# A change to a kernel

A Trainium2 kernel in raw Bass. Each change is traced through the code before it is run; then its result is given, and at the end why.

## The inputs

From the reference program:

~~~python
kernel_name = 'mk_perceiver_d4_seqx_r4_4fa2cb'
~~~

The reference program's inputs, by name, type and shape:

~~~text
x: float32 [2, 256, 256]
ctx_1024: float32 [2, 4096, 256]
mask_BxS2_ik0: int32 [2, 4096]
L0_xattn_q_w: float32 [256, 256]
L0_xattn_q_b: float32 [256]
L0_xattn_k_w: float32 [256, 256]
L0_xattn_k_b: float32 [256]
L0_xattn_v_w: float32 [256, 256]
L0_xattn_v_b: float32 [256]
L0_attn_w_down_q: float32 [128, 256]
L0_attn_w_down_kv: float32 [128, 256]
L0_attn_w_up_q: float32 [1024, 128]
L0_attn_w_up_k: float32 [1024, 128]
L0_attn_w_up_v: float32 [1024, 128]
L0_attn_w_out: float32 [256, 1024]
L0_attn_ln_scale: float32 [256]
L0_attn_ln_bias: float32 [256]
L0_ffn_w1: float32 [1024, 256]
L0_ffn_conv_w: float32 [1024, 1, 3]
L0_ffn_conv_b: float32 [1024]
L0_ffn_w2: float32 [256, 1024]
L1_xattn_Wq: float32 [256, 256]
L1_xattn_Wk: float32 [256, 256]
L1_xattn_Wv: float32 [256, 256]
L1_xattn_Wo: float32 [256, 256]
L1_attn_Wq: float32 [256, 256]
L1_attn_Wk: float32 [256, 256]
L1_attn_Wv: float32 [256, 256]
L1_attn_Wu: float32 [256, 256]
L1_attn_bu: float32 [256]
L1_ffn_gate_w: float32 [256, 16]
L1_ffn_gate_b: float32 [16]
L1_ffn_shared_wg: float32 [256, 128]
L1_ffn_shared_wu: float32 [256, 128]
L1_ffn_shared_wd: float32 [128, 256]
L1_ffn_experts_wg: float32 [16, 256, 128]
L1_ffn_experts_wu: float32 [16, 256, 128]
L1_ffn_experts_wd: float32 [16, 128, 256]
L2_attn_norm_w: float32 [256]
L2_attn_Wq: float32 [256, 1024]
L2_attn_Wkv: float32 [256, 2048]
L2_attn_Wout: float32 [1024, 256]
L2_attn_Wg: float32 [256, 16]
L2_ffn_W_r: float32 [256, 256]
L2_ffn_W_k: float32 [256, 256]
L2_ffn_W_v: float32 [256, 256]
L2_ffn_mu_r: float32 [256]
L2_ffn_mu_k: float32 [256]
L3_xattn_Wq: float32 [256, 256]
L3_xattn_Wk: float32 [256, 256]
L3_xattn_Wv: float32 [256, 256]
L3_xattn_Wp: float32 [256, 256]
L3_xattn_focusing_factor: float32 []
L3_attn_Wqkv: float32 [256, 768]
L3_attn_bqkv: float32 [768]
L3_attn_Wout: float32 [256, 256]
L3_attn_bout: float32 [256]
L3_ffn_wqkv: float32 [2, 256, 1536]
L3_ffn_q_scale: float32 [2, 64]
L3_ffn_k_scale: float32 [2, 64]
L3_ffn_wo: float32 [2, 512, 256]
L3_ffn_ln_g: float32 [2, 256]
L3_ffn_ln_b: float32 [2, 256]
L3_ffn_w1: float32 [2, 256, 1364]
L3_ffn_b1: float32 [2, 1364]
L3_ffn_w2: float32 [2, 682, 256]
L3_ffn_b2: float32 [2, 256]
~~~

## The kernel

This version passes the check below. Parts that the changes do not touch are left out, as marked.

~~~python
from contextlib import ExitStack
import numpy as np
import concourse.bass as bass
from concourse import mybir
F = mybir.dt.float32
R32 = mybir.dt.float32r
BF = mybir.dt.bfloat16
I32 = mybir.dt.int32
ALU = mybir.AluOpType
ACT = mybir.ActivationFunctionType
AX = mybir.AxisListType.X
BIG = float(2.0 ** 100)
# ... lines 13 to 18 stand in the diff
        self.serial = False
    def wait(self, *tokens):
        if self.serial and self.n > self.seen.get(id(self), 0):
            self.eng.wait_ge(self.sem, self.n)
            self.seen[id(self)] = self.n
        for t in tokens:
            if t is None:
                continue
            if isinstance(t, list):
                self.wait(*t)
                continue
            sem, key, value = t
            if self.seen.get(key, 0) < value:
                self.eng.wait_ge(sem, value)
                self.seen[key] = value
    def done(self, ins):
        self.n += 1
        ins.then_inc(self.sem, 1)
        return (self.sem, id(self), self.n)
    def last(self):
        return (self.sem, id(self), self.n) if self.n else None
class Queue:
    def __init__(self, engine, sems):
        self.engine, self.sems, self.count, self.i = engine, sems, [0] * len(sems), 0
    def go(self, out, src, *waits):
        i = self.i
        self.i = (i + 1) % len(self.sems)
        if self.count[i]:
            self.engine.wait((self.sems[i], (id(self), i), self.count[i]))
        self.engine.wait(*waits)
        self.count[i] += 16
        self.engine.eng.dma_start(out, src).then_inc(self.sems[i], 16)
        return (self.sems[i], (id(self), i), self.count[i])
class Slot:
    def __init__(self, ap):
        self.ap, self.free = ap, []
class Ring:
    def __init__(self, aps):
        self.slots, self.i = [Slot(a) for a in aps], 0
    def take(self):
        s = self.slots[self.i]
        self.i = (self.i + 1) % len(self.slots)
        return s
def build(nc, D, out, stage=12):
    ctx = ExitStack()
    with ctx:
        def sb(name, shape, dt=F):
            return ctx.enter_context(nc.sbuf_tensor(name, shape, dt))
        def sem(name):
            return ctx.enter_context(nc.semaphore(name))
        PE = Engine(nc.tensor, sem("s_pe"))
        DV = Engine(nc.vector, sem("s_dve"))
        AC = Engine(nc.scalar, sem("s_act"))
        PO = Engine(nc.gpsimd, sem("s_pool"))
        SP = Engine(nc.sync, sem("s_sp"))
        PO.serial = True
        Q = Queue(SP, [sem(f"s_d{i}") for i in range(100)])
        def now():
            return [PE.last(), DV.last(), AC.last(), PO.last()]
        def mm(o, l, r, *w, start=True, stop=True, inc=None, cols=False):
            PE.wait(*w)
            i = nc.tensor.matmul(o, l, r, start=start, stop=stop, skip_group_check=cols)
            return PE.done(i) if (stop if inc is None else inc) else None
        def tr(o, x, ident, *w):
            PE.wait(*w)
            return PE.done(nc.tensor.transpose(o, x, ident))
        def act(o, x, f, *w, **k):
            AC.wait(*w)
            return AC.done(nc.scalar.activation(o, x, f, **k))
        def ts(o, x, a, b, op0, op1, *w, E=DV, **k):
            E.wait(*w)
            if b is None:
                return E.done(E.eng.tensor_scalar(o, x, a, None, op0, **k))
            return E.done(E.eng.tensor_scalar(o, x, a, b, op0, op1, **k))
        def tt(o, x, y, op, *w, E=DV):
            E.wait(*w)
            return E.done(E.eng.tensor_tensor(o, x, y, op))
        def stt(o, x, s, y, op0, op1, *w, **k):
            DV.wait(*w)
            return DV.done(nc.vector.scalar_tensor_tensor(out=o, in0=x, scalar=s, in1=y, op0=op0, op1=op1, **k))
        def red(o, x, op, *w, **k):
            DV.wait(*w)
            return DV.done(nc.vector.tensor_reduce(o, x, AX, op, **k))
        def cp(o, x, *w, E=DV):
            E.wait(*w)
            if E is AC:
                return E.done(nc.scalar.activation(o, x, ACT.Copy))
            if E is PO:
                return E.done(nc.gpsimd.tensor_scalar(o, x, 1.0, None, ALU.mult))
            return E.done(E.eng.tensor_copy(o, x))
        def rec(o, x, *w):
            DV.wait(*w)
            return DV.done(nc.vector.reciprocal(o, x))
        def fill(o, v, *w, E=PO):
            E.wait(*w)
            return E.done(E.eng.memset(o, v))
        def rsqrt(o, x, c, op, *w):
            a = ts(o, x, c, None, op, None, *w)
            a = act(o, o, ACT.Sqrt, a)
            return rec(o, o, a)
        X = sb("X", [128, NT, 256])
        XN = sb("XN", [128, NT, 256])
# ... lines 121 to 127 stand in the diff
        sel = sb("sel", [128, 17])
        hm8 = sb("hm8", [128, 8])
        bmask = sb("bmask", [128, 2, 256])
        onesf = sb("onesf", [128, 128])
        XR0 = sb("XR0", [128, 1])
        st = sb("st", [128, NT, 6])
        mv = sb("mv", [128, NT, 2])
        rs = sb("rs", [128, NT])
        sm = sb("sm", [128, 256])
        PS = ctx.enter_context(nc.psum_tensor("PS", [128, 8, 512], F))
        banks = Ring([PS[:, i, :] for i in range(8)])
# ... lines 139 to 145 left out
        def wload(t, at, name, kt, n, *w, rows=None):
            v = wview(t, at, kt * n, (kt, n))
            src = D[name] if rows is None else rows
# ... lines 149 to 159 left out
        PE.wait(*cst)
        def layernorm(src, eps, *w, dst=None, E2=PO):
            dst = XN if dst is None else dst
# ... lines 163 to 172 left out
        def turn(src, toks, dst, evac=None, n=2, *w):
# ... lines 174 to 190 left out
        def tokp(lhs, kt, t, Wt, c0, n, toks, bank=None, at=0):
# ... lines 192 to 196 left out
        def selfattn(units, P, Pn, PT, rsum):
# ... lines 198 to 201 left out
            def first(i):
                u = units[i]
                b = banks.take()
                for q in range(2):
                    o = b.ap[:, q * 256:(q + 1) * 256]
                    s = True
                    if u["mask"] is not None:
                        mm(o, idb[:, :], msk[:, u["mask"], q * 256:(q + 1) * 256], b.free, start=True, stop=False)
                        s = False
                    k = mm(o, u["q"][:, q * 128:(q + 1) * 128], u["k"], u["w"], b.free, start=s, stop=True)
                j = i % 4
                nm = rsum[:, j * 8:j * 8 + 2]
                m = red(nm, b.ap.rearrange("p (a b) -> p a b", a=2), ALU.max, k, u_free.get(j), negate=True)
                p = ringP.take()
                ss = rsum[:, j * 8 + 2:j * 8 + 4]
                for q in range(2):
                    e = act(p.ap[:, q * 256:(q + 1) * 256], b.ap[:, q * 256:(q + 1) * 256], ACT.Exp, m, p.free,
                            bias=nm[:, q:q + 1], scale=1.0, accum_out=ss[:, q:q + 1])
                b.free = [e, m]
                r = rec(rsum[:, j * 8 + 4:j * 8 + 6], ss, e)
                rr = rsum[:, j * 8 + 4:j * 8 + 6]
                if u["gate"] is not None:
                    r = tt(rr, rr, u["gate"], ALU.mult, r)
# ... lines 225 to 231 stand in the diff
            def second(i):
                pn, z = S1.pop(i)
                b = banks.take()
                for k in range(2):
                    for q in range(2):
                        t = tr(b.ap[:, k * 256 + q * 128:k * 256 + (q + 1) * 128],
                               pn.ap[:, q * 256 + k * 128:q * 256 + (k + 1) * 128], idf[:, :], z, b.free)
                pn.free = [t]
                pt = ringT.take()
                c = cp(pt.ap, b.ap, t, pt.free, E=(DV, AC)[i % 2])
                b.free = [c]
                S2[i] = (pt, c)
            def third(i):
                pt, c = S2.pop(i)
                pt.free = [units[i]["pv"](pt.ap, c)]
# ... lines 247 to 254 left out
        def add_out(src, kt, Wt, toks, extra=None, dst=None):
            dst = X if dst is None else dst
# ... lines 257 to 273 left out
        m1 = ts(mrow[0:64, 128:256], mf[0:64, :], -BIG, None, ALU.mult, None, m1a)
# ... lines 275 to 281 left out
        b.free = [e]
# ... lines 283 to 287 left out
        b.free = [t_any]
        def load_l0x(*w):
# ... lines 290 to 293 left out
            return dict(q=q[0], k=k[0], v=v[0], tok=[q[1], k[1], v[1]] + c, qb=sm[:, 0:2], kb=sm[:, 2:4])
        def load_l1x(*w):
            r = {}
            tok = []
            for i, n in enumerate("qkvo"):
                r[n], t = wload(WB, 512 * i, "L1x_" + n, 2, 256, *w)
                tok.append(t)
            r["tok"] = tok
            return r
        def crossattn(W, lay, xn_tok):
            start = now() + [xn_tok]
            o = 0
            def part(n, dt=F):
                nonlocal o
# ... lines 308 to 335 stand in the diff
                    e = ts(q32[:, m, :], b.ap, W["qb"][:, m:m + 1], 0.25, ALU.add, ALU.mult, k, W["tok"])
                else:
                    for bb in range(2):
                        e = ts(q32[:, m, bb * 256:(bb + 1) * 256], b.ap[:, bb * 256:(bb + 1) * 256],
                               anyk[:, bb:bb + 1], 0.25, ALU.mult, ALU.mult, k, t_any)
                b.free = [e]
                h = cp(qp[0][:, m, :], q32[:, m, :], e)
                r = tt(qr[:, m, :], q32[:, m, :], qp[0][:, m, :], ALU.subtract, h)
                l = cp(qp[1][:, m, :], qr[:, m, :], r)
                l2 = tt(qp[2][:, m, :], qr[:, m, :], qp[1][:, m, :], ALU.subtract, l)
# ... lines 346 to 571 stand in the diff
        def load_l0a(*w):
            r, tok = {}, []
            at = 0
            for n, kt, m in (("dq", 2, 128), ("dkv", 2, 128), ("uq", 1, 1024), ("uqs", 1, 1024), ("uk", 1, 1024),
                             ("uks", 1, 1024), ("uv", 1, 1024), ("o", 8, 256), ("C", 1, 512), ("S", 1, 512)):
                r[n], t = wload(WB, at, "L0a_" + n, kt, m, *w)
                at += kt * m
# ... lines 579 to 585 left out
        tvb = Q.go(vbt, D["L0x_vb"].rearrange("(a n) -> a n", a=1).to_broadcast([128, 256]))
        if "fake0" in D:
            e = Q.go(X[:, :, :], D["fake0"].rearrange("(t p) n -> p t n", p=128), now(), ht)
            cp(XR0[:, :], X[:, 0, 0:1], e)
# ... lines 590 to 607 left out
        def heads64(k2, base):
            QZ = wview(WK, 0, 8192, (16, 512))
            return QZ
        QZ = wview(WK, 0, 8192, (16, 512))
# ... lines 612 to 619 left out
        XR = wview(WK, 30208, 1024, (4, 256))
# ... lines 621 to 629 left out
        W = WL0a
# ... lines 631 to 634 left out
        ht = turn(XR, ln2, HT, affine(g_, b_, W["tok"]))
# ... lines 636 to 641 left out
        def rope(n, ns, src, m, dsts, sc):
# ... lines 643 to 645 left out
            e1 = stt(u.ap, b.ap, sc, W["C"][:, 0, :], ALU.mult, ALU.mult, k, u.free, W["tok"])
            e2 = stt(v.ap, b2.ap, sc, W["S"][:, 0, :], ALU.mult, ALU.mult, k2, v.free)
# ... lines 648 to 656 left out
        def vproj(lhs, kt, Wv, c0, toks, dst=None, n=1024):
# ... lines 658 to 666 left out
        def attn64(nh, wts, mask, gate=None, gtok=None, OTv=None):
            OTv = OT if OTv is None else OTv
            units, held = [], {}
            for bb in range(2):
                for h in range(nh):
                    def pv(PTap, c, bb=bb, h=h):
# ... lines 673 to 702 left out
        XQ = wview(WK, 5120, 1024, (4, 256))
# ... lines 704 to 742 left out
        ht = turn(XQ, xq, HT)
# ... lines 744 to 799 left out
        ht = turn(XN, ln, HT)
        W = WL1x
# ... lines 802 to 830 left out
        ht = turn(XN, ln, HT)
# ... lines 832 to 835 left out
        def attn16(Wq, Wk, Wv, toks, sc, mask, qb=None, kb=None, vb=None):
# ... lines 837 to 888 left out
        W = WL1a
        PO.wait(*s3)
        AC.wait(*s3)
# ... lines 892 to 904 left out
        AC.wait(*s4)
        PO.wait(*s4)
        ln = layernorm(X, 1e-5, s4)
        ht = turn(XN, ln, HT)
# ... lines 909 to 974 left out
        ht = turn(XN, ln, HT)
        S = [wview(WK, 4096 * i, 4096) for i in range(4)]
        CT = Ring([wview(WK, 16384 + 1024 * i, 1024, (2, 512)) for i in range(3)])
        CN = Ring([wview(WK, 19456 + 2048 * i, 2048, (8, 256)) for i in range(3)])
        PT4 = Ring([wview(WK, 25600 + 512 * i, 512) for i in range(4)])
        mxs = wview(WK, 27648, 64)
        for bb in range(2):
# ... lines 982 to 1004 left out
            pend = []
            def pvx(item):
                cn, ld, j0, pts = item
# ... lines 1008 to 1017 left out
            for g in range(8):
                if g % 2 == 0:
                    cn = CN.take()
                    r0 = bb * 4096 + g * 512
                    ld = Q.go(cn.ap, D["ctx"][r0:r0 + 1024, :].rearrange("(t p) n -> p t n", p=128), s5, cn.free)
# ... lines 1023 to 1060 left out
        W = WL2a
# ... lines 1062 to 1074 left out
        ht = turn(XR, xr, HT, scaled)
# ... lines 1076 to 1109 left out
        W = WL2f
        ln = layernorm(X, 1e-5, s7)
        ht = turn(XN, ln, HT)
# ... lines 1113 to 1117 left out
        for f in range(2):
# ... lines 1119 to 1121 left out
            e2 = cp(dv[:, :, 0:1], hv[:, :, 0:1], ht)
# ... lines 1123 to 1143 left out
        s8 = now()
# ... lines 1145 to 1161 left out
        WL3a = load_l3a(s8)
        for e_ in (DV, AC, PO):
            e_.wait(*s8)
        W = WL3x
        ln = layernorm(X, 1e-5, s8)
        ht = turn(XN, ln, HT)
        NB = 4
        o_ = 0
        def part(n):
            nonlocal o_
            v = WK[:, o_:o_ + n]
            o_ += n
            return v
        CT = Ring([part(1024).rearrange("p (a b) -> p a b", a=2) for _ in range(3)])
        AXR = Ring([part(NB * 256).rearrange("p (a b) -> p a b", a=NB) for _ in range(2)])
        NPR = Ring([part(NB * 304).rearrange("p (a h c) -> p a h c", a=NB, h=16) for _ in range(2)])
        RPR = Ring([part(NB * 304).rearrange("p (a h c) -> p a h c", a=NB, h=16) for _ in range(2)])
# ... lines 1179 to 1185 stand in the diff
        GTs = part(1024).rearrange("p (b f c) -> p b f c", b=2, f=2)
        KV = part(2 * 2 * 272).rearrange("p (b c n) -> p b c n", b=2, c=2)
        YY = part(1024).rearrange("p (a b) -> p a b", a=4)
        YYT = part(1024).rearrange("p (a b) -> p a b", a=2)
        epsc = part(1)
# ... lines 1191 to 1197 stand in the diff
        for s in CNR.slots:
            pad.append(fill(s.ap[:, :, 256:257], 1.0, s8))
        focR = Ring([PS[:, i, :] for i in range(4)])
        GB = [Slot(PS[:, 4 + i, :]) for i in range(2)]
        for s in focR.slots + GB:
# ... lines 1203 to 1208 stand in the diff
                if i % 2 == 0:
                    b = focR.take()
                lhs, lt = lhs_of(i)
# ... lines 1212 to 1271 stand in the diff
                n = g * NB + i
                for c in range(2):
                    x = mm(GB[c].ap[:, 0:257], kh.ap[:, i, c * 128:(c + 1) * 128], cn.ap[:, i, 0:257], toks[i], ld,
                           GB[c].free, start=n == 0, stop=n == 31, inc=True)
            kh.free = [x]
            cn.free = [x]
            if g == 7:
                for c in range(2):
# ... lines 1280 to 1301 stand in the diff
        yv_ = []
        for bb in range(2):
            gt = []
            for f in range(2):
                b = banks.take()
                for c in range(2):
                    k = tr(b.ap[:, c * 128:(c + 1) * 128], GS[:, bb, c, f * 128:(f + 1) * 128], idf[:, :], gts, b.free)
                e = cp(GTs[:, bb, f, :], b.ap[:, 0:256], k)
# ... lines 1310 to 1312 left out
            for c in range(2):
                b = banks.take()
                for f in range(2):
                    x = mm(b.ap[:, 0:256], GTs[:, bb, f, c * 128:(c + 1) * 128], W["v"][:, f, :], gt, b.free,
                           start=f == 0, stop=f == 1)
                e = stt(KV[:, bb, c, 0:256], b.ap[:, 0:256], 1.0 / 256, bmask[:, c, :], ALU.mult, ALU.mult, x)
                b.free = [e]
                e2 = ts(KV[:, bb, c, 256:272], hm16[:, c, :], GS[:, bb, c, 256:257], 1.0 / 4096, ALU.mult, ALU.mult, t_hm, gts)
# ... lines 1321 to 1350 left out
        W = WL3a
        ln = layernorm(X, 1e-5, s9)
        ht = turn(XN, ln, HT)
# ... lines 1354 to 1362 left out
        XL = XN
# ... lines 1364 to 1372 left out
        XS = wview(WK, 30208, 1024, (4, 256))
        OT3 = wview(WK, 16384, 2048, (4, 512))
        for l in range(2):
            W = WL3f
            sl = now()
            for e_ in (DV, AC, PO):
                e_.wait(*sl)
# ... lines 1380 to 1389 left out
            def shifted(f, src, dst, k):
                if f == 0:
                    return cp(dst, src, k)
                sv = src.rearrange("p (b t) -> p b t", b=2)
                dv = dst.rearrange("p (b t) -> p b t", b=2)
                return cp(dv[:, :, 1:256], sv[:, :, 0:255], k, zz)
            ht = turn(XL, [xtok] * NT, HT, shifted)
            fin = []
            for which in range(2):
# ... lines 1399 to 1401 left out
                for t in range(NT):
# ... lines 1403 to 1414 left out
                    C = tab[:, t, 0:64] if which == 0 else tab[:, t, 128:192]
# ... lines 1416 to 1419 left out
                    e2 = tt(s3[:, :, 0:32], q3[:, :, 32:64], Sb[:, :, 0:32].to_broadcast([128, 8, 32]), ALU.mult, e, s.free, ttab, E=PO)
                    e2 = tt(s3[:, :, 32:64], q3[:, :, 0:32], Sb[:, :, 32:64].to_broadcast([128, 8, 32]), ALU.mult, e, E=PO)
# ... lines 1422 to 1425 left out
                for m in range(4):
# ... lines 1427 to 1429 left out
                    if which == 0:
                        e = cp(QZ[0:64, 2 * m, :], b.ap[0:64, :], k, zh, E=DV)
                        e2 = cp(QZ[64:128, 2 * m + 1, :], b.ap[64:128, :], k, zh, E=AC)
# ... lines 1433 to 1450 left out
            ht = turn(XS, ln, HT, affine(sm[:, 76:78], sm[:, 78:80], small))
            if l == 0:
                sw = now()
# ... lines 1454 to 1473 left out
            if l == 0:
                sw = now()
# ... lines 1476 to 1482 left out
def host_arrays(v):
# ... lines 1484 to 1495 left out
    ctx = C(v["ctx_1024"]).reshape(8192, 256)
# ... lines 1497 to 1516 left out
    ct = np.repeat(cos.T, 2, axis=0)
# ... lines 1518 to 1583 left out
    ms = [np.where(m, -BIG, 0.0).astype(f).reshape(2, 128, 256).transpose(1, 0, 2).reshape(128, 512) for m in ms]
# ... lines 1585 to 1591 left out
    A["c_hm16"] = hm
    A["c_bmask"] = np.ascontiguousarray(np.repeat(hm, 16, axis=1))
    lo = (np.arange(16)[None, :] < np.arange(16)[:, None]).astype(f)
    A["c_lower"] = np.ascontiguousarray(np.broadcast_to(lo.reshape(1, 256), (128, 256)))
    return A
def program(nc, arrays, stage=12):
# ... lines 1598 to 1603 stand in the diff
    import concourse.bacc as _bacc
    from concourse.bass_utils import run_bass_kernel_spmd as _run
    arrays = host_arrays(inputs)
    nc = _bacc.Bacc("TRN2", target_bir_lowering=False, num_devices=1)
    program(nc, arrays)
    r = _run(nc, [{"in_" + n: a for n, a in arrays.items()}], core_ids=[0])
    return np.asarray(r.results[0]["out_0"]).reshape(2, 256, 256)
~~~

## The check

Each version is built for the chip and then run in the instruction-level simulator with its race detector on. The run must end, and the outputs must be finite and agree with the reference within bounds. A version can fail by a data race, a semaphore race, a deadlock, NaN or inf, wrong values, a read of memory that it has not written, or a refusal by the build. The simulator fills memory that was never written with NaN and refuses most reads of bytes that still belong to an earlier tile.

## Change 1, to the kernel above

~~~diff
--- before.py
+++ after.py
@@ -13,6 +13,7 @@
 MAGIC = 12582912.0
 NT = 4
 HID = 682
+WKN = 34432
 class Engine:
     def __init__(self, eng, sem):
         self.eng, self.sem, self.n, self.seen = eng, sem, 0, {}
@@ -121,7 +122,7 @@
         HT = sb("HT", [128, 2, 512])
         WA = sb("WA", [128, 4096])
         WB = sb("WB", [128, 8704])
-        WK = sb("WK", [128, 33792])
+        WK = sb("WK", [128, WKN])
         idf = sb("idf", [128, 128])
         idb = sb("idb", [128, 128], BF)
         msk = sb("msk", [128, 3, 512], BF)
@@ -225,7 +226,7 @@
                 pn = ringN.take()
                 for q in range(2):
                     z = ts(pn.ap[:, q * 256:(q + 1) * 256], p.ap[:, q * 256:(q + 1) * 256], rr[:, q:q + 1], None,
-                           ALU.mult, None, r, pn.free, E=PO)
+                           ALU.mult, None, r, pn.free)
                 p.free = [z]
                 u_free[j] = z
                 S1[i] = (pn, z)
@@ -308,28 +309,28 @@
                 v = WK[:, o:o + n]
                 o += n
                 return v if dt is F else v.bitcast(dt)
-            KS = [part(2048, BF) for _ in range(3)]
+            KS = [part(2048, BF) for _ in range(4)]
             KH, KM, KL = part(2048, BF), part(2048, BF), part(2048, BF)
             CT = Ring([part(1024).rearrange("p (a b) -> p a b", a=2) for _ in range(2)])
             K32 = Ring([part(512) for _ in range(2)])
             V = [part(4832).rearrange("p (a b) -> p a b", a=32) for _ in range(2)]
-            PR = Ring([part(1024) for _ in range(3)])
+            PR = Ring([part(512) for _ in range(5)])
             QS = part(4096, BF).rearrange("p (h t) -> p h t", h=16)
-            PV = Ring([part(256) for _ in range(2)])
+            PV = Ring([part(256) for _ in range(1)])
             mx = part(64)
-            mxb = part(32, BF)
+            mxb = part(16, BF)
             mxr = part(16)
-            rd = part(16)
-            assert o <= 33792, o
-            ones16 = bmask
-            q32 = V[1][:, :, :].rearrange("p a b -> p (a b)")[:, 0:1024].rearrange("p (a b) -> p a b", a=2)
+            rd = Ring([part(36) for _ in range(2)])
+            assert o <= WKN, o
             qx = V[1][:, :, :].rearrange("p a b -> p (a b)")
+            q32 = qx[:, 0:1024].rearrange("p (a b) -> p a b", a=2)
             qp = [qx[:, 1024 + 512 * i:1536 + 512 * i].bitcast(BF).rearrange("p (a b) -> p a b", a=2) for i in range(3)]
             qr = qx[:, 2560:3584].rearrange("p (a b) -> p a b", a=2)
             qt = []
             DV.wait(*start)
             PO.wait(*start)
             AC.wait(*start)
+            PE.wait(*start)
             for m in range(2):
                 b, k = feat(W["q"], m * 128, 128, HT, 2, [xn_tok, W["tok"]])
                 if lay == 0:
@@ -346,226 +347,241 @@
                 qt += [h, l, l2]
             z1 = fill(QS[96:100, :, :], 1.0, start, E=DV)
             z2 = fill(QS[96:99, :, :], 0.0, z1, E=DV)
-            qsd = {}
-            for hh in range(16):
-                m, r0 = hh // 8, (hh % 8) * 16
-                for j, s in enumerate((0, 1, 2, 0, 1, 0)):
-                    qsd.setdefault(hh, []).append(
-                        Q.go(QS[16 * j:16 * j + 16, hh, :], qp[s][r0:r0 + 16, m, :], qt, start))
-            qdone = [x for v in qsd.values() for x in v]
-            ko = (0, 0, 0, 1, 1, 2)
-            kparts = (KH, KM, KL)
-            kst = []
-            for s in range(3):
-                kst.append(fill(KS[s][96:99, :], 1.0, start, E=PO))
+            free0 = now()
+            kst = [fill(KS[s][96:99, :], 1.0, E=PO) for s in range(4)]
+            sq_ = D["scrq"]
+            qw = [Q.go(sq_[s].rearrange("(m p) t -> p m t", p=128), qp[s], qt, start) for s in range(3)]
+            qd = [Q.go(QS[16 * j:16 * j + 16, :, :], sq_[s].rearrange("(h p) t -> p h t", p=16), qw[s], start)
+                  for j, s in enumerate((0, 1, 2, 0, 1, 0))]
             vc = []
             for s in range(2):
                 vv = V[s]
-                w = qdone if s == 1 else None
-                vc.append([fill(vv[:, :, 136:151], 0.0, start, w, E=PO),
-                           fill(vv[:, :, 0:136].rearrange("p a (h c) -> p a h c", c=17)[:, :, :, 16], 1.0, start, w, E=PO)])
-            kpar_free = [[], ]
-            state = dict(kfree=[], vfree=[[], []], ktok={}, vtok={}, kstfree=[[], [], []], stk={})
-            pj = [Slot(PS[:, 7, :])]
-            pj[0].free = start
-            P1 = Ring([PS[:, 4, :], PS[:, 5, :]])
-            ST = Ring([PS[:, 0:2, :], PS[:, 2:4, :]])
-            PVB = Slot(PS[:, 6, :])
-            for s in P1.slots + ST.slots + [PVB]:
-                s.free = start
+                vc.append(None)
+            def vconst(s, *w):
+                vv = V[s]
+                vc[s] = [fill(vv[:, :, 136:151], 0.0, *w, E=PO),
+                         fill(vv[:, :, 0:136].rearrange("p a (h c) -> p a h c", c=17)[:, :, :, 16], 1.0, *w, E=PO)]
+            vconst(0)
+            ko = (0, 0, 0, 1, 1, 2)
+            kparts = (KH, KM, KL)
+            kfree, vfree = [], [[], []]
+            ktok, vtok, stk, mtok = {}, {}, {}, {}
+            kstfree, mxfree = [[] for _ in range(4)], [[], []]
+            PJ = Ring([PS[:, 6, :], PS[:, 7, :]])
+            P1 = Ring([PS[:, 3, :], PS[:, 4, :]])
+            ST = Ring([PS[:, 0, :], PS[:, 1, :], PS[:, 2, :]])
+            PVB = Slot(PS[:, 5, :])
+            for s in PJ.slots + P1.slots + ST.slots + [PVB]:
+                s.free = free0
             cT = D["ctxT"]
-            def project(g, c):
-                bb, m = g // 2, g % 2
+            def chunk(g, c):
                 ct = CT.take()
+                bb = g // 2
                 src = cT[:, bb * 4096 + c * 512:bb * 4096 + (c + 1) * 512].rearrange("(t p) n -> p t n", p=128)
-                ld = Q.go(ct.ap, src, start, ct.free)
-                b = pj[0]
+                return ct, Q.go(ct.ap, src, start, ct.free)
+            def keys(g, c, ct, ld):
+                m = g % 2
+                b = PJ.take()
                 for k in range(2):
                     x = mm(b.ap, W["k"][:, k, m * 128:(m + 1) * 128], ct.ap[:, k, :], ld, b.free, W["tok"],
                            start=k == 0, stop=k == 1)
+                    if k == 0:
+                        yield
                 k32 = K32.take()
+                sl = slice(c * 512, (c + 1) * 512)
                 if lay == 0:
                     e = act(k32.ap, b.ap, ACT.Identity, x, k32.free, bias=W["kb"][:, m:m + 1], scale=1.0)
+                    h = act(KH[:, sl], b.ap, ACT.Identity, kfree, bias=W["kb"][:, m:m + 1], scale=1.0)
                 else:
                     e = act(k32.ap, b.ap, ACT.Copy, x, k32.free)
+                    h = act(KH[:, sl], b.ap, ACT.Copy, kfree)
+                b.free = [h]
+                ct.free = ct.free + [x]
+                r = tt(k32.ap, k32.ap, KH[:, sl], ALU.subtract, e, h, E=PO)
+                m1 = cp(KM[:, sl], k32.ap, r, kfree, E=DV)
+                l = tt(KL[:, sl], k32.ap, KM[:, sl], ALU.subtract, m1, kfree, E=PO)
+                k32.free = [l]
+                ktok.setdefault(g, []).append(l)
+                yield
+            def values(g, c, ct, ld):
+                m = g % 2
+                b = PJ.take()
+                for t in range(4):
+                    for k in range(2):
+                        x = mm(b.ap[:, t * 128:(t + 1) * 128], ct.ap[:, k, t * 128:(t + 1) * 128],
+                               W["v"][:, k, m * 128:(m + 1) * 128], ld, b.free, W["tok"], start=k == 0, stop=k == 1)
+                    if t < 3:
+                        yield
+                dst = V[g % 2][:, c * 4:c * 4 + 4, 0:136].rearrange("p a (h c) -> p a h c", c=17)[:, :, :, 0:16]
+                e = cp(dst, b.ap.rearrange("p (a h c) -> p a h c", a=4, h=8), x, vfree[g % 2], vc[g % 2], E=AC)
                 b.free = [e]
-                sl = slice(c * 512, (c + 1) * 512)
-                wf = state["kfree"]
-                h = cp(KH[:, sl], k32.ap, e, wf, E=PO)
-                r = tt(k32.ap, k32.ap, KH[:, sl], ALU.subtract, h, E=PO)
-                m1 = cp(KM[:, sl], k32.ap, r, E=PO)
-                l = tt(KL[:, sl], k32.ap, KM[:, sl], ALU.subtract, m1, E=PO)
-                k32.free = [l]
-                state["ktok"].setdefault(g, []).append(l)
+                ct.free = ct.free + [x]
+                vtok.setdefault(g, []).append(e)
                 yield
-                vv = V[g % 2]
-                for hf in range(2):
-                    b = pj[0]
-                    for q in range(2):
-                        t = hf * 2 + q
-                        for k in range(2):
-                            x = mm(b.ap[:, q * 128:(q + 1) * 128], ct.ap[:, k, t * 128:(t + 1) * 128],
-                                   W["v"][:, k, m * 128:(m + 1) * 128], b.free, start=k == 0, stop=k == 1)
-                    dst = vv[:, c * 4 + hf * 2:c * 4 + hf * 2 + 2, 0:136].rearrange("p a (h c) -> p a h c", c=17)
-                    for q in range(2):
-                        e = cp(dst[:, q, :, 0:16], b.ap[:, q * 128:(q + 1) * 128].rearrange("p (h c) -> p h c", c=16),
-                               x, state["vfree"][g % 2], vc[g % 2], E=AC)
-                    b.free = [e]
-                    state["vtok"].setdefault(g, []).append(e)
-                    ct.free = [x]
-                    yield
+            def allof(g, what):
+                for c in range(8):
+                    ct, ld = chunk(g, c)
+                    ct.free = []
+                    yield from what(g, c, ct, ld)
             def stack(s):
                 g, hh = s // 8, s % 8
-                ks = KS[s % 3]
-                tk = state["ktok"][g]
+                ks = KS[s % 4]
                 d = []
                 for j, pn in enumerate(ko):
-                    d.append(Q.go(ks[16 * j:16 * j + 16, :], kparts[pn][16 * hh:16 * hh + 16, :], tk,
-                                  state["kstfree"][s % 3], kst[s % 3]))
+                    d.append(Q.go(ks[16 * j:16 * j + 16, :], kparts[pn][16 * hh:16 * hh + 16, :], ktok[g],
+                                  kstfree[s % 4], kst[s % 4]))
                 d.append(Q.go(ks[99:100, :], scr[lay:lay + 1, (g // 2) * 4096:(g // 2) * 4096 + 4096], md[lay],
-                              state["kstfree"][s % 3]))
-                state["stk"][s] = d
+                              kstfree[s % 4]))
+                stk[s] = d
                 if hh == 7:
-                    state["kfree"] = d
-            state["mtok"] = {}
-            mxfree = [[], []]
-            def pass1_steps(s):
+                    kfree[:] = d
+            def where(s):
                 g, hh = s // 8, s % 8
-                bb, h = g // 2, (g % 2) * 8 + hh
-                ks = KS[s % 3]
+                return g, hh, g // 2, (g % 2) * 8 + hh
+            state = {}
+            def rowmax(s):
+                g, hh, bb, h = where(s)
+                ks = KS[s % 4]
                 mt = mx[:, (s % 2) * 32:(s % 2) * 32 + 32]
-                tk = []
                 for q in range(2):
                     for c in range(8):
                         b = P1.take()
                         x = mm(b.ap, QS[0:100, h, bb * 256 + q * 128:bb * 256 + (q + 1) * 128],
-                               ks[0:100, c * 512:(c + 1) * 512], state["stk"][s], qsd[h], z2, b.free)
+                               ks[0:100, c * 512:(c + 1) * 512], stk[s], qd, z2, b.free)
                         e = red(mt[:, q * 8 + c:q * 8 + c + 1], b.ap, ALU.max, x, mxfree[s % 2])
                         b.free = [e]
-                        tk.append(e)
-                        yield
+                        if q * 8 + c < 15:
+                            yield
                 state["p1"] = x
                 nm = mxr[:, (s % 2) * 8:(s % 2) * 8 + 2]
                 r1 = mxr[:, (s % 2) * 8 + 2:(s % 2) * 8 + 4]
                 nb = mxb[:, (s % 2) * 8:(s % 2) * 8 + 8].rearrange("p (q c) -> p q c", c=4)
-                a = red(nm, mt[:, 0:16].rearrange("p (a b) -> p a b", a=2), ALU.max, tk[-1], mxfree[s % 2], negate=True)
+                a = red(nm, mt[:, 0:16].rearrange("p (a b) -> p a b", a=2), ALU.max, e, mxfree[s % 2], negate=True)
                 h1 = cp(nb[:, :, 0], nm, a)
                 r = tt(r1, nm, nb[:, :, 0], ALU.subtract, h1)
                 h2 = cp(nb[:, :, 1], r1, r)
                 h3 = tt(nb[:, :, 2], r1, nb[:, :, 1], ALU.subtract, h2)
-                state["mtok"][s] = (nb, [h1, h2, h3])
+                mtok[s] = (nb, [h1, h2, h3])
+                yield
             def maxrow(s):
-                g, hh = s // 8, s % 8
-                bb, h = g // 2, (g % 2) * 8 + hh
-                nb, w = state["mtok"][s]
-                b = pj[0]
+                g, hh, bb, h = where(s)
+                nb, w = mtok[s]
+                b = PJ.take()
                 bv = b.ap.bitcast(BF)
                 for q in range(2):
                     PE.wait(w, b.free)
                     x = PE.done(nc.tensor.transpose(bv[96:99, q * 128:(q + 1) * 128], nb[:, q, 0:3], idb[:, :]))
-                e = cp(QS[96:99, h, bb * 256:bb * 256 + 256], bv[96:99, 0:256], x, state["p1x"])
+                e = cp(QS[96:99, h, bb * 256:bb * 256 + 256], bv[96:99, 0:256], x, state["p1"])
                 b.free = [e]
                 mxfree[s % 2] = [x]
                 state["mrow"] = e
-            def finish(s):
-                g, hh = s // 8, s % 8
-                bb, h = g // 2, (g % 2) * 8 + hh
-                pv = PV.take()
-                e = cp(pv.ap, PVB.ap[:, 0:256], state["pvt"], pv.free)
-                PVB.free = [e]
-                b = pj[0]
+            def finish(s, part):
+                g, hh, bb, h = where(s)
+                if part == 0:
+                    pv = PV.take()
+                    e = cp(pv.ap, PVB.ap[:, 0:256], state["pvt"], pv.free)
+                    PVB.free = [e]
+                    state["pvs"] = (pv, e)
+                    return
+                pv, e = state["pvs"]
+                b = PJ.take()
                 for q in range(2):
-                    x = mm(b.ap[:, q * 17:q * 17 + 17], pv.ap[:, q * 128:(q + 1) * 128], sel[:, :], e, b.free)
+                    x = tr(b.ap[:, q * 128:(q + 1) * 128], pv.ap[:, q * 128:(q + 1) * 128], idf[:, :], e, b.free)
                 pv.free = [x]
-                r = rec(rd[:, 0:2], b.ap[:, 0:34].rearrange("p (a b) -> p a b", a=2)[:, :, 16], x, state.get("rdfree"))
+                r_ = rd.take()
+                sm_ = r_.ap[:, 0:34].rearrange("p (a b) -> p a b", a=2)
+                e = red(sm_, b.ap[:, 0:256].rearrange("p (a j c) -> p a c j", a=2, j=4)[:, :, 0:17, :], ALU.add, x, r_.free)
+                b.free = [e]
+                r = rec(r_.ap[:, 34:36], sm_[:, :, 16], e)
                 for q in range(2):
                     t = 2 * bb + q
                     if lay == 0:
-                        e = stt(X[:, t, 16 * h:16 * h + 16], b.ap[:, q * 17:q * 17 + 16], rd[:, q:q + 1],
+                        e = stt(X[:, t, 16 * h:16 * h + 16], sm_[:, q, 0:16], r_.ap[:, 34 + q:35 + q],
                                 X[:, t, 16 * h:16 * h + 16], ALU.mult, ALU.add, r)
                     else:
-                        e = ts(XN[:, t, 16 * h:16 * h + 16], b.ap[:, q * 17:q * 17 + 16], rd[:, q:q + 1], None,
+                        e = ts(XN[:, t, 16 * h:16 * h + 16], sm_[:, q, 0:16], r_.ap[:, 34 + q:35 + q], None,
                                ALU.mult, None, r)
-                b.free = [e]
-                state["rdfree"] = [e]
+                r_.free = [e]
                 return e
-            def projgen(g):
-                for c in range(8):
-                    yield from project(g, c)
             def drain(it):
                 for _ in it:
                     pass
-            drain(projgen(0))
-            stack(0)
-            stack(1)
-            drain(pass1_steps(0))
-            state["p1x"] = state["p1"]
+            NS = 32
+            for c in range(8):
+                ct, ld = chunk(0, c)
+                ct.free = []
+                drain(keys(0, c, ct, ld))
+            vconst(1, qw)
+            for hh in range(3):
+                stack(hh)
+            drain(allof(0, values))
+            drain(rowmax(0))
             maxrow(0)
-            NS = 32
-            todo = None
-            fin = None
             prev = None
+            kwork = vwork = iter(())
             for s in range(NS):
-                g, hh = s // 8, s % 8
-                bb, h = g // 2, (g % 2) * 8 + hh
-                if hh == 0 and g < 3:
-                    todo = None
-                if hh == 5 and g < 3:
-                    pass
-                ks = KS[s % 3]
+                g, hh, bb, h = where(s)
+                if hh == 0:
+                    vwork = allof(g + 1, values) if g < 3 else iter(())
+                if hh == 5:
+                    drain(vwork)
+                    kwork = allof(g + 1, keys) if g < 3 else iter(())
+                ks = KS[s % 4]
                 V_ = V[g % 2]
-                p1 = pass1_steps(s + 1) if s + 1 < NS else iter(())
+                p1 = rowmax(s + 1) if s + 1 < NS else iter(())
                 mrow = state["mrow"]
                 pend = []
-                def flush(item):
-                    c, pr, e = item
+                def flush(c, items):
                     for j in range(4):
+                        pr, e = items[j // 2]
                         x = mm(PVB.ap[32 * j:32 * j + 32, 0:256], V_[:, c * 4 + j, 17 * hh:17 * hh + 32],
-                               pr.ap[:, j * 256:(j + 1) * 256], e, PVB.free, state["vtok"][g], start=c == 0,
+                               pr.ap[:, (j % 2) * 256:(j % 2) * 256 + 256], e, PVB.free, vtok[g], start=c == 0,
                                stop=c == 7, inc=(j == 3), cols=True)
-                    pr.free = [x]
+                    for pr, e in items:
+                        pr.free = [x]
                     state["pvt"] = x
-                for c in range(8):
+                for i in range(16):
                     sT = ST.take()
-                    for j in range(4):
-                        kt = c * 4 + j
-                        x = mm(sT.ap[:, j // 2, (j % 2) * 256:(j % 2) * 256 + 256], ks[0:100, kt * 128:(kt + 1) * 128],
+                    for j in range(2):
+                        kt = i * 2 + j
+                        x = mm(sT.ap[:, j * 256:j * 256 + 256], ks[0:100, kt * 128:(kt + 1) * 128],
                                QS[0:100, h, bb * 256:bb * 256 + 256], mrow, sT.free)
                     pr = PR.take()
-                    e = act(pr.ap, sT.ap.rearrange("p a b -> p (a b)"), ACT.Exp, x, pr.free)
+                    e = act(pr.ap, sT.ap, ACT.Exp, x, pr.free)
                     sT.free = [e]
-                    state["lastS"] = x
-                    for _ in range(3 if c < 4 else 2):
+                    lastS = x
+                    pend.append((pr, e))
+                    if i < 12:
                         next(p1, None)
-                    if c == 1 and prev is not None:
-                        fin = finish(prev)
-                    pend.append((c, pr, e))
-                    if len(pend) > 1:
-                        flush(pend.pop(0))
-                    if todo is not None and c % 1 == 0:
-                        next(todo, None)
-                        if hh >= 5:
-                            next(todo, None)
-                if s == NS - 1:
-                    pass
+                        if i % 3 == 2:
+                            next(p1, None)
+                    if i == 0 and prev is not None:
+                        finish(prev, 0)
+                    if i == 2 and prev is not None:
+                        finish(prev, 1)
+                    if i % 2 == 1 and i >= 3:
+                        flush((i - 3) // 2, [pend.pop(0), pend.pop(0)])
+                    if i % 2 == 0:
+                        next(vwork, None)
+                    next(kwork, None)
                 drain(p1)
-                flush(pend.pop(0))
+                if s + 1 < NS:
+                    maxrow(s + 1)
+                flush(7, [pend.pop(0), pend.pop(0)])
+                kstfree[s % 4] = [lastS]
                 if hh == 7:
-                    state["vfree"][g % 2] = [state["pvt"]]
-                state["kstfree"][s % 3] = [state["lastS"]]
-                if s + 2 < NS:
-                    if (s + 2) % 8 == 0 and todo is not None:
-                        drain(todo)
-                        todo = None
+                    vfree[g % 2] = [state["pvt"]]
+                if hh < 5:
+                    stack(s + 3)
+                elif g < 3 and hh == 6:
+                    drain(kwork)
                     stack(s + 2)
-                if s + 1 < NS:
-                    state["p1x"] = state["p1"]
-                    maxrow(s + 1)
+                    stack(s + 3)
+                elif g < 3 and hh == 7:
+                    stack(s + 3)
                 prev = s
-                if hh == 5 and g < 3:
-                    todo = projgen(g + 1)
-                    state["kneed"] = True
-            return finish(prev)
+            finish(prev, 0)
+            return finish(prev, 1)
         W = load_l0x()
         ln = layernorm(X, 1e-5, xl)
         ht = turn(XN, ln, HT)
@@ -1179,7 +1195,7 @@
         M8R = Ring([part(NB * 128).rearrange("p (a h c) -> p a h c", a=NB, h=16) for _ in range(2)])
         KHR = Ring([part(NB * 256).rearrange("p (a b) -> p a b", a=NB) for _ in range(2)])
         CNR = Ring([part(NB * 260).rearrange("p (a b) -> p a b", a=NB) for _ in range(3)])
-        stR = Ring([part(32) for _ in range(3)])
+        stR = Ring([part(32) for _ in range(4)])
         QH = part(1024).rearrange("p (a b) -> p a b", a=4)
         QHT = part(1024).rearrange("p (a b) -> p a b", a=2)
         GS = part(2 * 2 * 260).rearrange("p (b c n) -> p b c n", b=2, c=2)
@@ -1191,7 +1207,7 @@
         t_eps = fill(epsc, 1e-6, s8)
         hm16 = part(32).rearrange("p (a b) -> p a b", a=2)
         t_hm = Q.go(hm16, D["c_hm16"].rearrange("(t p) n -> p t n", p=128), s8)
-        assert o_ <= 33792
+        assert o_ + 64 <= WKN, o_
         pad = []
         for s in NPR.slots:
             pad.append(fill(s.ap[:, :, :, 16:19], 5.0, s8))
@@ -1203,6 +1219,7 @@
             s.free = list(s8) + [PE.last(), DV.last(), AC.last()]
         def focus(lhs_of, Wm, wtok, dst):
             ax, npr, rpr, m8, sts = AXR.take(), NPR.take(), RPR.take(), M8R.take(), stR.take()
+            axw, sw = ax.free, sts.free
             sv = sts.ap
             e1 = []
             for i in range(NB):
@@ -1212,60 +1229,51 @@
                 for k in range(2):
                     x = mm(b.ap[:, (i % 2) * 256:(i % 2) * 256 + 256], lhs[k], Wm[:, k, 0:256], lt, wtok, b.free,
                            start=k == 0, stop=k == 1)
-                po = b.ap[:, (i % 2) * 256:(i % 2) * 256 + 256]
-                y0 = act(ax.ap[:, i, :], po, ACT.Copy, x, ax.free, scale=-0.01)
-                e = stt(ax.ap[:, i, :], ax.ap[:, i, :], 1.0, po, ALU.mult, ALU.max, y0, sts.free,
-                        accum_out=sv[:, i:i + 1])
+                if i % 2 == 0:
+                    continue
+                y0 = act(ax.ap[:, i - 1:i + 1, :].rearrange("p a b -> p (a b)"), b.ap, ACT.Copy, x, axw, scale=-0.01)
+                for j in (i - 1, i):
+                    e = stt(ax.ap[:, j, :], ax.ap[:, j, :], 1.0, b.ap[:, (j % 2) * 256:(j % 2) * 256 + 256],
+                            ALU.mult, ALU.max, y0, sw, accum_out=sv[:, j:j + 1])
+                    e1.append(e)
                 b.free = [e]
-                e1.append(e)
             axf = ax.ap.rearrange("p a b -> p (a b)")
             l = act(axf, axf, ACT.Ln, e1, t_eps, bias=epsc[:, 0:1], scale=1.0)
-            z = ts(axf, axf, W["ff"], None, ALU.mult, None, l, W["tok"], E=PO)
+            z = ts(axf, axf, W["ff"], None, ALU.mult, None, l, W["tok"])
             m = red(sv[:, 4:8], ax.ap, ALU.max, z, negate=True)
+            yield
             e2 = []
             for i in range(NB):
                 e2.append(act(ax.ap[:, i, :], ax.ap[:, i, :], ACT.Exp, m, bias=sv[:, 4 + i:5 + i], scale=1.0,
                               accum_out=sv[:, 8 + i:9 + i]))
+            for i in range(NB):
+                src = ax.ap[:, i, :].rearrange("p (h c) -> p h c", c=16)[:, :, ::-1]
+                en = act(npr.ap[:, i, :, 0:16], src, ACT.Copy, e2[i], npr.free, pad, scale=-1.0)
+            ax.free = [en]
+            yield
             n1 = ts(sv[:, 12:16], sv[:, 0:4], 1.0 / 256, 1e-6, ALU.mult, ALU.add, e1[-1])
             r1 = rec(sv[:, 16:20], sv[:, 8:12], e2[-1])
             f = stt(sv[:, 20:24], sv[:, 12:16], -1.0, sv[:, 16:20], ALU.mult, ALU.mult, n1, r1)
             toks = []
             for i in range(NB):
-                src = ax.ap[:, i, :].rearrange("p (h c) -> p h c", c=16)[:, :, ::-1]
-                e = act(npr.ap[:, i, :, 0:16], src, ACT.Copy, e2[i], npr.free, pad, scale=-1.0)
-                if i == NB - 1:
-                    ax.free = [e]
-                mm8 = []
+                DV.wait(en, m8.free)
                 for h in range(16):
-                    DV.wait(e, m8.free)
-                    mm8.append(DV.done(nc.vector.max(m8.ap[:, i, h, :], npr.ap[:, i, h, :])))
+                    x = DV.done(nc.vector.max(m8.ap[:, i, h, :], npr.ap[:, i, h, :]))
+            for i in range(NB):
+                DV.wait(x, rpr.free)
                 for h in range(16):
-                    DV.wait(mm8[h], rpr.free)
                     q = DV.done(nc.vector.match_replace(rpr.ap[:, i, h, :], m8.ap[:, i, h, :], npr.ap[:, i, h, :], 0.0))
                 d_, dfree = dst(i)
-                o = ts(d_.rearrange("p (h c) -> p h c", c=16), rpr.ap[:, i, :, 0:16][:, :, ::-1], sv[:, 20 + i:21 + i],
-                       None, ALU.mult, None, q, f, dfree, E=PO)
+                AC.wait(q, f, dfree)
+                o = act(d_.rearrange("p (h c) -> p h c", c=16), rpr.ap[:, i, :, 0:16][:, :, ::-1], ACT.Copy,
+                        scale=sv[:, 20 + i:21 + i])
                 toks.append(o)
             m8.free = [q]
             npr.free = [q]
             rpr.free = [o]
             sts.free = [o]
-            return toks
-        qh = focus(lambda i: ([HT[:, k, i * 128:(i + 1) * 128] for k in range(2)], ht), W["q"], W["tok"],
-                   lambda i: (QH[:, i, :], None))
-        SB = [Slot(PS[:, 6 + i, :]) for i in range(2)]
-        for s in SB:
-            s.free = list(s8) + [PE.last(), DV.last(), AC.last()]
-        qht = []
-        for f in range(2):
-            b = SB[f]
-            for t in range(NT):
-                k = tr(b.ap[:, t * 128:(t + 1) * 128], QH[:, t, f * 128:(f + 1) * 128], idf[:, :], qh[t], b.free)
-            e = cp(QHT[:, f, :], b.ap, k)
-            b.free = [e]
-            qht.append(e)
-        gts = []
-        pend = []
+            yield toks
+        gts, pend = [], []
         def gram(item):
             kh, cn, ld, toks, bb, g = item
             for i in range(NB):
@@ -1280,22 +1288,52 @@
                     e = cp(GS[:, bb, c, 0:257], GB[c].ap[:, 0:257], x, E=AC)
                     GB[c].free = [e]
                     gts.append(e)
-        for bb in range(2):
-            for g in range(8):
-                ct = CT.take()
-                src = D["ctxT"][:, bb * 4096 + g * 512:bb * 4096 + (g + 1) * 512].rearrange("(t p) n -> p t n", p=128)
-                ld = Q.go(ct.ap, src, s8, ct.free)
-                cn = CNR.take()
-                r0 = bb * 4096 + g * 512
-                ld2 = Q.go(cn.ap[:, :, 0:256], D["ctx"][r0:r0 + 512, :].rearrange("(t p) n -> p t n", p=128), s8, cn.free)
-                kh = KHR.take()
-                toks = focus(lambda i: ([ct.ap[:, k, i * 128:(i + 1) * 128] for k in range(2)], ld), W["k"], W["tok"],
-                             lambda i: (kh.ap[:, i, :], kh.free))
-                ct.free = [PE.last()]
-                pend.append((kh, cn, [ld2, pad], toks, bb, g))
-                if len(pend) > 1:
-                    gram(pend.pop(0))
-        gram(pend.pop(0))
+        def unit(u):
+            if u == 0:
+                f = focus(lambda i: ([HT[:, k, i * 128:(i + 1) * 128] for k in range(2)], ht), W["q"], W["tok"],
+                          lambda i: (QH[:, i, :], None))
+                next(f)
+                return f, None
+            bb, g = (u - 1) // 8, (u - 1) % 8
+            ct = CT.take()
+            src = D["ctxT"][:, bb * 4096 + g * 512:bb * 4096 + (g + 1) * 512].rearrange("(t p) n -> p t n", p=128)
+            ld = Q.go(ct.ap, src, s8, ct.free)
+            cn = CNR.take()
+            r0 = bb * 4096 + g * 512
+            ld2 = Q.go(cn.ap[:, :, 0:256], D["ctx"][r0:r0 + 512, :].rearrange("(t p) n -> p t n", p=128), s8, cn.free)
+            kh = KHR.take()
+            f = focus(lambda i: ([ct.ap[:, k, i * 128:(i + 1) * 128] for k in range(2)], ld), W["k"], W["tok"],
+                      lambda i: (kh.ap[:, i, :], kh.free))
+            next(f)
+            ct.free = [PE.last()]
+            return f, (kh, cn, [ld2, pad], bb, g)
+        live = {}
+        for u in range(17 + 3):
+            if u < 17:
+                live[u] = unit(u)
+            if 0 <= u - 1 < 17:
+                next(live[u - 1][0])
+            if 0 <= u - 2 < 17:
+                f, rest = live.pop(u - 2)
+                toks = next(f)
+                if rest is None:
+                    qh = toks
+                else:
+                    kh, cn, lds, bb, g = rest
+                    pend.append((kh, cn, lds, toks, bb, g))
+            if len(pend) > 1 or (pend and u >= 19):
+                gram(pend.pop(0))
+        SB = [Slot(PS[:, 6 + i, :]) for i in range(2)]
+        for s in SB:
+            s.free = list(s8) + [PE.last(), DV.last(), AC.last()]
+        qht = []
+        for f in range(2):
+            b = SB[f]
+            for t in range(NT):
+                k = tr(b.ap[:, t * 128:(t + 1) * 128], QH[:, t, f * 128:(f + 1) * 128], idf[:, :], qh[t], b.free)
+            e = cp(QHT[:, f, :], b.ap, k)
+            b.free = [e]
+            qht.append(e)
         s8b = now()
         for bk in banks.slots:
             bk.free = list(s8b)
@@ -1598,6 +1636,7 @@
     D = {n: nc.dram_tensor("in_" + n, a.shape, mybir.dt.from_np(a.dtype), kind="ExternalInput").ap()
          for n, a in arrays.items()}
     D["scr"] = nc.dram_tensor("scratch_mask", [2, 8192], BF, kind="Internal").ap()
+    D["scrq"] = nc.dram_tensor("scratch_q", [3, 256, 512], BF, kind="Internal").ap()
     out = nc.dram_tensor("out_0", [512, 256], F, kind="ExternalOutput").ap()
     build(nc, D, out, stage)
 def kernel(**inputs):
~~~

### Trace

1. Hunks in order.
- `WKN = 34432` sizes WK (was 33792).
- selfattn: the `pn` scaling moves from Pool to DVE.
- crossattn: four KS stacks, PR 5x512, one PV, smaller `mxb`, `rd` as a ring; q stacking through the new DRAM tensor `scrq`; PSUM split ST 0-2, P1 3-4, PVB 5, PJ 6-7; generators `keys`, `values`, `rowmax`; `finish` in two parts.
- `program` declares `scrq` [3,256,512] BF.

2. Space. crossattn parts: KS 8192, K parts 6144 (14336), CT 2048 (16384), K32 1024 (17408), V 9664 (27072), PR 2560 (29632), QS 4096 (33728), PV 256 (33984), mx 64, mxb 16, mxr 16, rd 72: 34152, under 34432. Printed SBUF tensors in bytes: WK 137728, X/XN/HT 12288, WA 16384, WB 34816, idf 512, idb 256, msk 3072, sel 68, hm8 32, bmask 2048, onesf 512, XR0/st/mv/rs 148, sm 1024: 208888, against about 212992 usable (208 KiB). Padding is small; lines 139 to 145 are not shown. It fits on the printed lines. The L3 cross-attention's parts add to about 23.6k words.

3. Is q stacking ordered? `qw` writes `sq_[s]` after `qt`; each `qd` waits `qw[s]`, the full 16 of its own semaphore, as the Trainium skill's DMA page asks of a dependent DMA. V[1], which holds q, is refilled only by `vconst(1, qw)`, and `values` for g=1 waits `vc[1]`. The DVE reads of q32 and qr precede `qt`. Ordered.

4. KS ring. At s=0 `stack(3)` goes to slot 3, new. At s=1 `stack(4)` goes to slot 0, with `kstfree[0] = [lastS]` of s=0; rowmax(0) lies earlier on PE. At s=6: `drain(kwork)`, then stack(8) to slot 0 (user 4) and stack(9) to slot 1 (user 5); at s=7 stack(10) to slot 2. rowmax(8) is written at s=7, after stack(8). No missing entry.

5. Does `kfree`, only the DMAs of hh=7, cover the DMAs of hh=6 that read KH? At s=5, i=0, `next(p1)` makes PE wait `stk[6]` before the first keys matmul. ACT's KH write waits that matmul's `x`, and the Pool and DVE writes follow it. Covered through PE.

6. PJ has two slots and generators hold one over a yield. `values` takes a bank at i=0 and evacuates it at i=6; in between only `finish(prev, 1)` at i=2 takes the other. The second chunk spans i=8 to 14, and `maxrow` comes after. `keys` holds from even i to odd i, while `finish` at i=2 runs before that trip's `next(kwork)`. No bank is retaken with a stale `free`.

7. PR with 5 slots: i=5 reuses slot 0, item 0, flushed at i=3; i=7 reuses item 2, flushed at i=5. The flush for c=6 is at i=15, c=7 after the loop. rowmax has 16 yields, and 12+4 `next` calls match. PVB: `finish(prev, 0)` at i=0 sets PVB.free before flush(0) at i=3. The transpose-and-reduce in `finish` sums four 32-column groups of 17, shape [128,2,17], which fits `sm_`.

8. Now the focus pipeline. In trip u: A(u) is inside `unit(u)`, then B(u-1), then C(u-2), then perhaps `gram`. AXR has 2 slots: A(u) needs B(u-2), traced in trip u-1; good. NPR: B(u) in trip u+1 reads `npr.free`, set by C(u-2) in trip u; good. stR: A(u) needs C(u-4), trip u-2; good. KHR: C(u) in trip u+2 reads `kh.free` late, and gram(u-2) belongs to trip u+1; good. CT: `ct.free = [PE.last()]` follows A at once; good.

9. CNR has 3 slots and `cn.free` is read at once inside `unit(u)`, by `ld2 = Q.go(cn.ap[:, :, 0:256], ..., s8, cn.free)`. When is gram(u-3) traced?
- Trip 1: unit 1 takes slot 0. Trip 2: unit 2, slot 1. C(0) gives qh, nothing is pended.
- Trip 3: unit 3, slot 2; C(1) appends, pend length 1, and `if len(pend) > 1 or (pend and u >= 19)` is false.
- Trip 4: `unit(4)` comes first and takes slot 0. Its `free` is still `[]`, as only `cn.free = [x]` inside gram sets it and no gram has run. The load is issued. Only then C(2) appends and gram(1) is traced, reading slot 0.
- Middle, trip 10: unit 10 takes slot 0 of unit 7. Its `free` still holds gram(4)'s token; gram(7) is traced at the end of trip 10.
- Trip 16: slot 0 again, with gram(13) at the end of the same trip.

10. Does something else order the load after gram(1)? SP waits `s8`, the reuse of one of 100 queue semaphores, and `ct.free` of unit 1 (PE after A(1)). None is after gram(1). On PE, gram(1) comes after A(4), which waits unit 4's `ct` load, issued on SP just before `ld2`. Of the `cn` loads, gram(1) itself waits only `ld2` of unit 1. So the write of unit 4's 512 rows to slot 0 and gram(1)'s read of it are unordered on every schedule. If the write wins, the Gram matrix pairs unit 1's keys with unit 4's context, so values go wrong too.

11. Other places. The final trips: u=18 appends unit 16 and runs gram(15), u=19 runs gram(16); none is lost. The QHT transposes wait `qh[t]` and use banks 6 and 7, outside focR and GB. In stage C, `AC.wait(q, f, dfree)` covers the DVE producers. The per-partition `scale` operand is a form the Trainium skill's ScalarE page allows. No cycle of waits is seen: every wait names an already traced instruction.

12. Weighing: crossattn closes on the printed lines. The one fault is the context ring CNR, whose reuse distance of three trips equals the delay to its gram, with the take placed ahead of the release. It holds from trip 4 on, irrespective of timing, and a race detector would meet the access before the output comparison. The forecast is a data race between the `cn` load and the Gram matmuls.

Verdict before the run: it fails with a data race (chance of passing: 4 in 100).

### Result

The version failed with a data race.

~~~text
RaceCondition: Single-core race (core 0)
WRITE(WK) without proper synchronization with prior op WRITE(WK) that updates s_d36 to 128, but this WRITE only waited on s_d36 >= 112. Both are SDMA packets (numbered per (queue, engine) ring, over the whole run, in the order their producers registered them): prior is packets on HWDGE queue of SP (qSPDynamicHW) engines 0,1,2,3,4,5,6,7,8,9,10,11,12,13,14,15 (#736 on engine 0); current is packets on HWDGE queue of SP (qSPDynamicHW) engines 0,1,2,3,4,5,6,7,8,9,10,11,12,13,14,15 (#742 on engine 0): same ring (engine 0), but no packet from #736 up to (not including) #742 carries DMB or WB, and a b [cut]
Prior Instruction I-22534 :  SP DMACopy wait:S[s_d36]>=112 out=[dt.float32@WK_set+13056:[[34432, 128], [260, 4], [1, 256]]] in=[dt.float32@in_ctx_set:[[256, 128], [32768, 4], [1, 256]]] queue=qSPDynamicHW mode=Copy oob_is_err=True cce_op=AluOpType.bypass single_packet=False ant_dge_precooked=True  update:S[s_d36]+=16
Current Instruction I-22962 :  SP DMACopy wait:S[s_d42]>=112 out=[dt.float32@WK_set+13056:[[34432, 128], [260, 4], [1, 256]]] in=[dt.float32@in_ctx_set+393216:[[256, 128], [32768, 4], [1, 256]]] queue=qSPDynamicHW mode=Copy oob_is_err=True cce_op=AluOpType.bypass single_packet=False ant_dge_precooked=True  update:S[s_d42]+=16
~~~

## Trying a fix

Step 9 found it. `WK_set+13056` is CNR slot 0; I-22534 is unit 1's load, I-22962 unit 4's (`in_ctx_set+393216` is row 1536). A repair must trace gram before slot reuse: a fourth slot does so without reordering the pipeline. No other printed ring repeats the slip.

~~~diff
--- before.py
+++ after.py
@@ -1195,5 +1195,5 @@
         M8R = Ring([part(NB * 128).rearrange("p (a h c) -> p a h c", a=NB, h=16) for _ in range(2)])
         KHR = Ring([part(NB * 256).rearrange("p (a b) -> p a b", a=NB) for _ in range(2)])
-        CNR = Ring([part(NB * 260).rearrange("p (a b) -> p a b", a=NB) for _ in range(3)])
+        CNR = Ring([part(NB * 260).rearrange("p (a b) -> p a b", a=NB) for _ in range(4)])
         stR = Ring([part(32) for _ in range(4)])
         QH = part(1024).rearrange("p (a b) -> p a b", a=4)
~~~

Unit 5 now reuses slot 0 in trip 5, after gram(1) was traced in trip 4; every later reuse likewise sees a fresh `cn.free`, and the PE token also covers the old load. Printed parts end at 24625 of 34432 words, and `pad` fills all slots. Later parts move by 1040 words, a small risk if a left-out line uses a fixed offset there. The output values are still unseen. Chance of passing: 88 in 100.

The patched version passed the check.

The pass confirms that the reported race is gone and that the moved parts break nothing checked in the simulator; the patched version was not run on a chip. The patch cures the fault and keeps the order of the pipeline. It gives up 1040 words of WK. Tracing gram(u-3) ahead of `unit(u)` would have been another place to mend, with three slots kept.

## Why change 1 failed

The rule is on the Trainium skill's DMA page: a later DMA on the same queue does not wait for an earlier one's write, so a wait on the earlier one's completion has to order the two. That wait may be indirect: gram waits on the load, and the next load into the slot waits on gram's token. Before the change each gram was traced one iteration after its slot was taken, two before the slot came round again. After it, gram(u-3) is traced in trip u, when `unit(u)` has already read `cn.free` without that token.

A chip would be exposed too, since gram(1) follows A(4) on PE and may read unit 4's rows (not run).

The trace in hindsight. The forecast was right. Steps 9 and 10 decided it, and both hold. Recounted and agreeing: 34152 words, 208888 bytes, 16 rowmax yields, and the gram trips for units 1, 7 and 13.

The pair reported is another one than step 12's "between the `cn` load and the Gram matmuls": it is unit 1's load against unit 4's load. Both follow from the same missing token.

The patched version passed with crossattn unchanged, which supports steps 3 to 7 in the simulator. Step 2 left lines 139 to 145 open; the build settled space.

To carry over. When a loop is turned into a software pipeline, compare for each ring the trip in which a slot is retaken and its `free` read with the trip in which the last consumer sets it; in the same trip, check which comes first in the code.
